# A change to a kernel

A Trainium2 kernel in raw Bass. Each change is traced through the code before it is run; then its result is given, and at the end why.

## The inputs

The reference program's inputs, by name, type and shape:

~~~text
x: float32 [8, 256, 128]
cond_1024: float32 [8, 128]
mask_BxS_ik0: int32 [8, 256]
L0_cond_norm_w: float32 [128]
L0_cond_scale_w: float32 [128, 128]
L0_cond_scale_b: float32 [128]
L0_cond_shift_w: float32 [128, 128]
L0_cond_shift_b: float32 [128]
L0_cond_qkv_w: float32 [384, 128]
L0_cond_proj_w: float32 [128, 128]
L0_cond_proj_b: float32 [128]
L0_cond_mlp_w1: float32 [1024, 128]
L0_cond_mlp_b1: float32 [1024]
L0_cond_mlp_w2: float32 [128, 512]
L0_cond_mlp_b2: float32 [128]
~~~

## The kernel

This version passes the check below. Lines that stand in the diff are not repeated here, as marked.

~~~python
from contextlib import ExitStack
import concourse.bass as bass
from concourse import mybir
F32 = mybir.dt.float32
BF16 = mybir.dt.bfloat16
I32 = mybir.dt.int32
U32 = mybir.dt.uint32
ALU = mybir.AluOpType
ACT = mybir.ActivationFunctionType
AX = mybir.AxisListType
C = 128
B, N = 8, 256
TOK = B * N
H, D = 16, 8
MLP = 4 * C
G = H // 2
CH = 512
NC = TOK // CH
BC = CH // N
KT = N // 128
VW = D + 1
EPS = 1e-6
MASKED = -float(2 ** 100)
ONES_BF16 = 0x3F803F80
RUNS = [(0, 3), (3 * D, 2), (5 * D, 1)]
ROW_MASK = 6 * D
# ... lines 27 to 32 stand in the diff
    return 2 * u + (max(u, 1) - 1) // 4
def turn_item(k):
    return min(2 * (4 * k + 5), 2 * UNITS) + k
# ... lines 36 to 42 stand in the diff
            return ctx.enter_context(nc.sbuf_tensor(name, shape, dt))
        def sem(name):
            return ctx.enter_context(nc.semaphore(name))
        x_sb = sb("x_sb", [C, TOK])
        c_sb = sb("c_sb", [C, B])
        vec = sb("vec", [C, NVEC])
        mask_sb = sb("mask_sb", [B, N], I32)
        scale_w = sb("scale_w", [C, C])
        shift_w = sb("shift_w", [C, C])
# ... lines 52 to 96 stand in the diff
        s_x = [sem(f"s_x{c}") for c in range(NC)]
        s_wa = sem("s_wa")
        s_wb = sem("s_wb")
        s_const = sem("s_const")
        s_fill = sem("s_fill")
        s_sig = sem("s_sig")
        s_cond = sem("s_cond")
        s_small = sem("s_small")
        s_tab = sem("s_tab")
        s_sq = sem("s_sq")
        s_ss = sem("s_ss")
        s_rs = sem("s_rs")
        s_inv = sem("s_inv")
# ... lines 110 to 123 stand in the diff
        s_mp = sem("s_mp")
        s_mr = [sem(f"s_mr{i}") for i in range(2)]
        s_b = sem("s_b")
        s_e = sem("s_e")
        s_pv = sem("s_pv")
        s_od = sem("s_od")
        s_ow = [sem(f"s_ow{i}") for i in range(2)]
        s_or = [sem(f"s_or{c}") for c in range(NC)]
        s_on = sem("s_on")
        s_proj = sem("s_proj")
        s_y = sem("s_y")
        s_sq2 = sem("s_sq2")
        s_ss2 = sem("s_ss2")
        s_rs2 = sem("s_rs2")
        s_xn2 = sem("s_xn2")
        s_h2 = sem("s_h2")
        s_w1 = sem("s_w1")
        s_th = sem("s_th")
        s_silu = sem("s_silu")
        s_gated = sem("s_gated")
        s_w2 = sem("s_w2")
        s_out = sem("s_out")
        s_store = sem("s_store")
        block = ctx.enter_context(nc.Block())
        def stack_row(par, r):
# ... lines 149 to 219 stand in the diff
            sp.wait_ge(s_store, 16 * NC)
        @block.gpsimd
        def _(pool):
            nc.gpsimd.memset(mean_w[:, :], 1.0 / C).then_inc(s_const, 1)
            nc.gpsimd.memset(ident[:, :], 0.0).then_inc(s_const, 1)
            nc.gpsimd.memset(eye8[:, :], 0.0).then_inc(s_const, 1)
            pool.wait_ge(s_const, 3)
            nc.gpsimd.affine_select(out=eye8[:, :], in_=eye8[:, :], compare_op=ALU.not_equal, fill=1.0, base=0,
                                    pattern=[[-1, B]], channel_multiplier=1).then_inc(s_const, 1)
            nc.gpsimd.affine_select(out=ident[:, :], in_=ident[:, :], compare_op=ALU.not_equal, fill=1.0, base=0,
                                    pattern=[[-1, C]], channel_multiplier=1).then_inc(s_const, 1)
# ... lines 231 to 267 stand in the diff
            pe.wait_ge(s_cond, 2)
            nc.tensor.matmul(bank[:, 0, 0:B], scale_w[:, :], cond[:, :], start=True, stop=True)
            nc.tensor.matmul(bank[:, 1, 0:B], shift_w[:, :], cond[:, :], start=True, stop=True).then_inc(s_small, 1)
            pe.wait_ge(s_const, 6)
            pe.wait_ge(s_tab, 5)
            nc.tensor.matmul(bank[:, 2, 0:B], ones[:, :], any_diag[:, :], start=True, stop=True).then_inc(s_small, 1)
            def mean_square(c):
                pe.wait_ge(s_sq, c + 1)
                if c >= 2:
# ... lines 277 to 290 stand in the diff
                    pe.wait_ge(s_v_out, c)
                for t in range(CH // C):
                    mm = nc.tensor.matmul(bank[:, 7, t * C:(t + 1) * C], h[:, c % 2, t * C:(t + 1) * C],
                                          qkv_w[:, 2 * C:3 * C], start=True, stop=True)
# ... lines 295 to 309 stand in the diff
                n = turn_item(k)
                pe.wait_ge(s_ad, n - 1)
# ... lines 312 to 330 stand in the diff
                b, g = divmod(2 * q, G)
                k = q // 2
                pe.wait_ge(s_e, 2 * q + 2)
                if q == 0:
                    pe.wait_ge(s_zero, 1)
                if q % 2 == 0 and k >= 2:
                    pe.wait_ge(s_od, k - 1)
                for t in range(KT):
                    for j in range(4):
                        mm = nc.tensor.matmul(bank[32 * j:32 * j + VW, 6 + k % 2, (q % 2) * N:(q % 2 + 1) * N],
                                              v_all[:, b, t, 2 * g + j, :],
# ... lines 342 to 348 stand in the diff
            pe.wait_ge(s_const, 8)
            pe.wait_ge(s_v_out, NC)
            for u in range(UNITS):
                if u + G < UNITS:
                    query_scores(u + G)
                if u % 4 == 0 and u < UNITS - 4:
                    turn_maxima(u // 4 + 1)
# ... lines 356 to 395 stand in the diff
                act.wait_ge(s_x[c], 16)
                if c >= 2:
                    act.wait_ge(s_ss, c - 1)
                nc.scalar.activation(sq[:, c % 2, :], x_sb[:, c * CH:(c + 1) * CH], ACT.Square).then_inc(s_sq, 1)
            def power(t, exponent, s, n):
                nc.scalar.activation(t, t, ACT.Ln).then_inc(s, 1)
                act.wait_ge(s, n)
# ... lines 403 to 474 stand in the diff
            dve.wait_ge(s_tab, 3)
            nc.vector.tensor_reduce(out=any_valid[:, :], in_=valid[:, :], axis=AX.X, op=ALU.max).then_inc(s_tab, 1)
            dve.wait_ge(s_tab, 4)
            nc.vector.reciprocal(sig[:, :], sig[:, :]).then_inc(s_cond, 1)
            dve.wait_ge(s_cond, 1)
            nc.vector.tensor_tensor(cond[:, :], c_sb[:, :], sig[:, :], ALU.mult).then_inc(s_cond, 1)
            dve.wait_ge(s_const, 5)
            nc.vector.tensor_scalar(any_diag[:, :], eye8[:, :], any_valid[:, :], None, ALU.mult).then_inc(s_tab, 1)
            nc.vector.tensor_scalar(valid[:, :], valid[:, :], 1.0, -MASKED, ALU.subtract, ALU.mult).then_inc(s_cond, 1)
# ... lines 484 to 490 stand in the diff
                                    ALU.add, ALU.add).then_inc(s_tab, 1)
            dve.wait_ge(s_tab, 9)
            nc.vector.tensor_scalar(gain[:, :], gain[:, :], 0.1, 10.0, ALU.max, ALU.min).then_inc(s_tab, 1)
            dve.wait_ge(s_tab, 10)
            nc.vector.tensor_scalar(gain[:, :], gain[:, :], vec[:, V_NORM:V_NORM + 1], None, ALU.mult).then_inc(s_tab, 1)
# ... lines 496 to 502 stand in the diff
                for i in range(BC):
                    b = BC * c + i
                    if c >= 2:
# ... lines 506 to 540 stand in the diff
                    dve.wait_ge(s_mp, 2 * (k - 1))
# ... lines 542 to 577 stand in the diff
            def add_out(c):
                dve.wait_ge(s_w2, c + 1)
# ... lines 580 to 595 stand in the diff
def kernel(x, cond_1024, mask_BxS_ik0, L0_cond_norm_w, L0_cond_scale_w, L0_cond_scale_b, L0_cond_shift_w,
           L0_cond_shift_b, L0_cond_qkv_w, L0_cond_proj_w, L0_cond_proj_b, L0_cond_mlp_w1, L0_cond_mlp_b1,
           L0_cond_mlp_w2, L0_cond_mlp_b2):
    import numpy as np
    import concourse.bacc as bacc
    from concourse.bass_utils import run_bass_kernel_spmd
    def turned(a):
# ... lines 603 to 609 stand in the diff
        "mask": np.ascontiguousarray(mask_BxS_ik0),
        "vecs": turned(np.concatenate(vectors, axis=0)),
        "scale_wt": turned(L0_cond_scale_w),
        "shift_wt": turned(L0_cond_shift_w),
        "qkv_wt": turned(L0_cond_qkv_w),
        "proj_wt": turned(L0_cond_proj_w),
        "w1_t": turned(L0_cond_mlp_w1),
        "w2_t": np.ascontiguousarray(w2),
    }
    nc = bacc.Bacc("TRN2", target_bir_lowering=False, num_devices=1)
    args = [nc.dram_tensor(name, a.shape, mybir.dt.from_np(a.dtype), kind="ExternalInput").ap()
            for name, a in arrays.items()]
    out_t = nc.dram_tensor("out_t", (C, TOK), F32, kind="ExternalOutput").ap()
    build(nc, *args, out_t)
    result = run_bass_kernel_spmd(nc, [arrays], core_ids=[0]).results[0]["out_t"]
    return np.ascontiguousarray(result.T).reshape(B, N, C)
~~~

## The check

Each version is built for the chip and then run in the instruction-level simulator with its race detector on. The run must end, and the outputs must be finite and agree with the reference within bounds. A version can fail by a data race, a semaphore race, a deadlock, NaN or inf, wrong values, a read of memory that it has not written, or a refusal by the build. The simulator fills memory that was never written with NaN and refuses most reads of bytes that still belong to an earlier tile.

## Change 1, to the kernel above

~~~diff
--- before.py
+++ after.py
@@ -27,6 +27,8 @@
 ROW_MAX = ROW_MASK + 1
 HALVES = 2 * B
 UNITS = B * G
+MT = MLP // C
+LATE = 4
 V_NORM, V_SCALE_B, V_SHIFT_B, V_PROJ_B, V_B2, V_B1 = 0, 1, 2, 3, 4, 5
 NVEC = V_B1 + 2 * MLP // C
 def unit_item(u):
@@ -36,7 +38,7 @@
 def build(nc, x_t, c_t, mask, vecs, scale_wt, shift_wt, qkv_wt, proj_wt, w1_t, w2_t, out_t):
     q_parts = nc.dram_tensor("q_parts", [H, 3, D, TOK], BF16).ap()
     k_parts = nc.dram_tensor("k_parts", [H, 3, D, TOK], BF16).ap()
-    o_rows = nc.dram_tensor("o_rows", [B, H, VW, N], F32).ap()
+    o_rows = nc.dram_tensor("o_rows", [B, H, 32, N], F32).ap()
     ctx = ExitStack()
     with ctx:
         def sb(name, shape, dt=F32):
@@ -52,45 +54,44 @@
         qkv_w = sb("qkv_w", [C, 3 * C])
         proj_w = sb("proj_w", [C, C])
         w1 = sb("w1", [C, 2 * MLP])
-        w2 = sb("w2", [C, MLP // C, C])
+        w2 = sb("w2", [C, MT, C])
         mean_w = sb("mean_w", [C, C])
         ones = sb("ones", [B, C])
         ident = sb("ident", [C, C], BF16)
         eye8 = sb("eye8", [B, B])
-        ones_row = sb("ones_row", [1, G * N], BF16)
+        ones_row = sb("ones_row", [1, CH], BF16)
         sig = sb("sig", [C, B])
         cond = sb("cond", [C, B])
         gain = sb("gain", [C, B])
         shift = sb("shift", [C, B])
-        half_b1 = sb("half_b1", [C, MLP // C])
+        half_b1 = sb("half_b1", [C, MT])
         valid = sb("valid", [B, N])
         any_valid = sb("any_valid", [B, 1])
         any_diag = sb("any_diag", [B, B])
         mask_add = sb("mask_add", [B, N], BF16)
-        q_scale = sb("q_scale", [C, B])
+        any_all = sb("any_all", [C, B])
         sq = sb("sq", [C, 2, CH])
-        rs = sb("rs", [C, 2, CH])
+        rs = sb("rs", [C, NC, CH])
         xn = sb("xn", [C, 2, CH])
         h = sb("h", [C, 2, CH])
-        qk = sb("qk", [C, 2, 2, CH])
+        o_den = sb("o_den", [C, NC, CH])
         rest = sb("rest", [C, 2, 2, CH])
         parts = sb("parts", [C, 2, 2, 3, CH], BF16)
         v_all = sb("v_all", [C, B, KT, H, VW])
-        k_stack = sb("k_stack", [C, B, G, N], BF16)
-        q_stack = [sb(f"q_stack{p}", [C, B, G, N], BF16) for p in range(2)]
-        neg_max = sb("neg_max", [C, 2, G, KT])
-        max_parts = sb("max_parts", [C, 2, KT, 2, G], BF16)
+        k_stack = sb("k_stack", [C, NC, G, CH], BF16)
+        q_stack = [sb(f"q_stack{p}", [C, NC, G, CH], BF16) for p in range(2)]
+        neg_max = sb("neg_max", [C, 2, KT, 2, G // 2])
+        max_parts = sb("max_parts", [C, 2, KT, 2, 2, G // 2], BF16)
         max_rows = sb("max_rows", [2 * G, 2, N], BF16)
         p_exp = sb("p_exp", [C, 4, 2, KT, N])
         o_sb = sb("o_sb", [C, 2, CH])
         o_num = sb("o_num", [C, NC, CH])
-        o_den = qk.rearrange("p c i t -> p (c i) t")
         y = rest.rearrange("p c i t -> p (c i) t")
         sq2, rs2 = sq, parts.rearrange("p c i j t -> p (c i j t)").bitcast(F32)[:, 0:NC * CH].rearrange("p (c t) -> p c t", c=NC)
-        after_attention = p_exp.rearrange("p u r t q -> p (u r t q)").rearrange("p (s t) -> p s t", t=CH)
-        h2 = after_attention[:, 0:NC, :]
-        x1_half, th, silu = qk[:, 0, :, :], qk[:, 1, :, :], xn
-        gated = after_attention[:, NC:NC + 3, :]
+        free = k_stack[:, 0:NC - 1, :, :].rearrange("p c g t -> p (c g t)").bitcast(F32)\
+                                         .rearrange("p (s t) -> p s t", t=CH)
+        xn2 = h2 = free[:, 0:NC, :]
+        x1_half, th, gated, silu = free[:, 4:6, :], free[:, 6:8, :], free[:, 8:11, :], xn
         out_sb = o_num
         bank = ctx.enter_context(nc.psum_tensor("bank", [C, 8, CH], F32))
         s_in = sem("s_in")
@@ -110,14 +111,16 @@
         s_inv2 = sem("s_inv2")
         s_rec = sem("s_rec")
         s_xn = sem("s_xn")
+        s_mid = sem("s_mid")
         s_h = sem("s_h")
         s_qk = sem("s_qk")
         s_v = sem("s_v")
-        s_qk_out = sem("s_qk_out")
+        s_part0 = [sem("s_part0_q"), sem("s_part0_k")]
+        s_rest = [sem("s_rest_q"), sem("s_rest_k")]
         s_v_out = sem("s_v_out")
         s_split = [sem("s_split_q"), sem("s_split_k")]
         s_pw = [sem(f"s_pw{i}") for i in range(2)]
-        s_stack = [sem(f"s_stack{b}") for b in range(B)]
+        s_stack = [sem(f"s_stack{c}") for c in range(NC)]
         s_zero = sem("s_zero")
         s_a = sem("s_a")
         s_ad = sem("s_ad")
@@ -149,71 +152,54 @@
             return 64 * par + r
         @block.sync
         def _(sp):
+            sp.dma_start(x_sb[:, 0:CH], x_t[:, 0:CH]).then_inc(s_x[0], 16)
             sp.dma_start(c_sb[:, :], c_t).then_inc(s_in, 16)
             sp.dma_start(vec[:, :], vecs).then_inc(s_in, 16)
             sp.dma_start(mask_sb[:, :], mask).then_inc(s_in, 16)
-            sp.dma_start(x_sb[:, 0:CH], x_t[:, 0:CH]).then_inc(s_x[0], 16)
+            sp.dma_start(x_sb[:, CH:2 * CH], x_t[:, CH:2 * CH]).then_inc(s_x[1], 16)
             sp.dma_start(scale_w[:, :], scale_wt).then_inc(s_wa, 16)
             sp.dma_start(shift_w[:, :], shift_wt).then_inc(s_wa, 16)
             sp.dma_start(qkv_w[:, :], qkv_wt).then_inc(s_wa, 16)
-            for c in range(1, NC):
+            for c in range(2, NC):
                 sp.dma_start(x_sb[:, c * CH:(c + 1) * CH], x_t[:, c * CH:(c + 1) * CH]).then_inc(s_x[c], 16)
             sp.dma_start(proj_w[:, :], proj_wt).then_inc(s_wb, 16)
             sp.dma_start(w1[:, :], w1_t).then_inc(s_wb, 16)
             sp.dma_start(w2[:, :, :], w2_t).then_inc(s_wb, 16)
             for c in range(NC):
-                for i, (scratch, s) in enumerate(((q_parts, s_split[0]), (k_parts, s_split[1]))):
-                    sp.wait_ge(s, 4 * (c + 1))
+                for i, scratch in enumerate((q_parts, k_parts)):
+                    sp.wait_ge(s_split[i], 2 * (c + 1))
                     for j in range(3):
                         sp.dma_start(scratch[:, j, :, c * CH:(c + 1) * CH],
                                      parts[:, c % 2, i, j, :]).then_inc(s_pw[c % 2], 16)
                 sp.wait_ge(s_pw[c % 2], 96 * (c // 2 + 1))
                 if c == 0:
                     sp.wait_ge(s_tab, 6)
-                for b in range(BC * c, BC * c + BC):
-                    sp.wait_ge(s_fill, 3 * (b + 1))
-                    for par in range(2):
-                        for first, n in RUNS:
-                            for stack, scratch, j in ((k_stack, k_parts, 3 - n), (q_stack[par], q_parts, 0)):
-                                rows = scratch.rearrange("(g r) j d t -> r (j d) g t", r=2)
-                                sp.dma_start(stack[stack_row(par, first):stack_row(par, first + n * D), b, :, :],
-                                             rows[par, j * D:(j + n) * D, :, b * N:(b + 1) * N]).then_inc(s_stack[b], 16)
-                        r = stack_row(par, ROW_MASK)
-                        sp.dma_start(k_stack[r:r + 1, b, :, :],
-                                     mask_add[b:b + 1, :].unsqueeze(1).to_broadcast([1, G, N])).then_inc(s_stack[b], 16)
-                        sp.dma_start(q_stack[par][r:r + 1, b, :, :],
-                                     ones_row[:, :].rearrange("a (g t) -> a g t", g=G)).then_inc(s_stack[b], 16)
-            def rows_of_maxima(k):
-                b, half = divmod(k, 2)
-                sp.wait_ge(s_ad, turn_item(k) + 1)
-                for j in range(2):
-                    for par in range(2):
-                        r = stack_row(par, ROW_MAX + j)
-                        sp.dma_start(q_stack[par][r:r + 1, b, 4 * half:4 * half + 4, :],
-                                     max_rows[8 * j + 4 * par:8 * j + 4 * par + 4, k % 2, :]).then_inc(s_mr[k % 2], 16)
-            def store_rows(k):
+                sp.wait_ge(s_fill, 3 * (c + 1))
+                for par in range(2):
+                    for first, n in RUNS:
+                        for stack, scratch, j in ((k_stack, k_parts, 3 - n), (q_stack[par], q_parts, 0)):
+                            rows = scratch.rearrange("(g r) j d t -> r (j d) g t", r=2)
+                            sp.dma_start(stack[stack_row(par, first):stack_row(par, first + n * D), c, :, :],
+                                         rows[par, j * D:(j + n) * D, :, c * CH:(c + 1) * CH]).then_inc(s_stack[c], 16)
+                    r = stack_row(par, ROW_MASK)
+                    for i in range(BC):
+                        b = BC * c + i
+                        sp.dma_start(k_stack[r:r + 1, c, :, i * N:(i + 1) * N],
+                                     mask_add[b:b + 1, :].unsqueeze(1).to_broadcast([1, G, N])).then_inc(s_stack[c], 16)
+                    sp.dma_start(q_stack[par][r:r + 1, c, :, :],
+                                 ones_row[:, :].unsqueeze(1).to_broadcast([1, G, CH])).then_inc(s_stack[c], 16)
+            for k in range(HALVES):
                 b, half = divmod(k, 2)
                 sp.wait_ge(s_od, k + 1)
-                for j in range(4):
-                    dst = o_rows[b, 8 * half:8 * half + 8, :, :].rearrange("(q j) r t -> j r q t", j=4)
-                    sp.dma_start(dst[j], o_sb[32 * j:32 * j + VW, k % 2, :].rearrange("r (q t) -> r q t", q=2))\
-                      .then_inc(s_ow[k % 2], 16)
-            def load_channels(b):
-                for i in range(2):
-                    sp.wait_ge(s_ow[i], 64 * (b + 1))
-                c, at = divmod(b, BC)
-                sp.dma_start(o_num[:, c, at * N:(at + 1) * N], o_rows[b, :, 0:D, :]).then_inc(s_or[c], 16)
-                for i in range(H):
-                    sp.dma_start(o_den[D * i:D * (i + 1), c, at * N:(at + 1) * N],
-                                 o_rows[b, i, D:D + 1, :].to_broadcast([D, N])).then_inc(s_or[c], 16)
-            rows_of_maxima(0)
-            rows_of_maxima(1)
-            for k in range(HALVES):
-                if k + 2 < HALVES:
-                    rows_of_maxima(k + 2)
-                store_rows(k)
-                if k % 2:
-                    load_channels(k // 2)
+                dst = o_rows[b, 8 * half:8 * half + 8, :, :].rearrange("(q j) r t -> (j r) q t", j=4)
+                sp.dma_start(dst, o_sb[:, k % 2, :].rearrange("r (q t) -> r q t", q=2)).then_inc(s_ow[k % 2], 16)
+                if half:
+                    for i in range(2):
+                        sp.wait_ge(s_ow[i], 16 * (b + 1))
+                    c, at = divmod(b, BC)
+                    sp.dma_start(o_num[:, c, at * N:(at + 1) * N], o_rows[b, :, 0:D, :]).then_inc(s_or[c], 16)
+                    sp.dma_start(o_den[:, c, at * N:(at + 1) * N],
+                                 o_rows[b, :, D:D + 1, :].to_broadcast([H, D, N])).then_inc(s_or[c], 16)
             for c in range(NC):
                 sp.wait_ge(s_out, c + 1)
                 sp.dma_start(out_t[:, c * CH:(c + 1) * CH], out_sb[:, c, :]).then_inc(s_store, 16)
@@ -231,37 +217,34 @@
             nc.gpsimd.memset(ones[:, :], 1.0).then_inc(s_const, 1)
             nc.gpsimd.memset(ones_row[:, :], 1.0).then_inc(s_const, 1)
             nc.gpsimd.memset(v_all[:, :, :, :, D:VW], 1.0).then_inc(s_const, 1)
-            def fill(b):
-                words = [t[:, b, :, :].rearrange("p g t -> p (g t)").bitcast(U32) for t in (k_stack, *q_stack)]
-                nc.gpsimd.memset(words[0], ONES_BF16).then_inc(s_fill, 1)
-                nc.gpsimd.memset(words[1], 0).then_inc(s_fill, 1)
-                nc.gpsimd.memset(words[2], 0).then_inc(s_fill, 1)
+            def fill(c):
+                for stack, word in ((k_stack, ONES_BF16), (q_stack[0], 0), (q_stack[1], 0)):
+                    nc.gpsimd.memset(stack[:, c, :, :].rearrange("p g t -> p (g t)").bitcast(U32), word)\
+                      .then_inc(s_fill, 1)
+            def last_part(c):
+                pool.wait_ge(s_mid, c + 1)
+                nc.gpsimd.tensor_tensor(parts[:, c % 2, 1, 0, :], rest[:, c % 2, 1, :], parts[:, c % 2, 1, 1, :],
+                                        ALU.subtract).then_inc(s_split[1], 2)
             fill(0)
             for c in range(NC):
-                for b in range(BC * c, BC * c + BC):
-                    at = (b % BC) * N
-                    pool.wait_ge(s_xn, b + 1)
-                    if c >= 2:
-                        pool.wait_ge(s_v, c - 1)
-                    nc.gpsimd.tensor_scalar(h[:, c % 2, at:at + N], xn[:, c % 2, at:at + N], shift[:, b:b + 1], None,
-                                            ALU.add).then_inc(s_h, 1)
-                for b in range(BC * c + 1, min(BC * c + 1 + BC, B)):
-                    fill(b)
+                last_part(c)
+                if c + 1 < NC:
+                    fill(c + 1)
             for k in range(HALVES):
                 pool.wait_ge(s_ad, unit_item(4 * k + 3) + 2)
                 if k >= 2:
                     pool.wait_ge(s_a, turn_item(k - 2) + 1)
-                neg = neg_max[:, k % 2, :, :].rearrange("p g q -> p q g")
-                nc.gpsimd.tensor_copy(max_parts[:, k % 2, :, 0, :], neg).then_inc(s_mp, 1)
+                neg = neg_max[:, k % 2, :, :, :]
+                nc.gpsimd.tensor_copy(max_parts[:, k % 2, :, :, 0, :], neg).then_inc(s_mp, 1)
                 pool.wait_ge(s_mp, 2 * k + 1)
-                nc.gpsimd.tensor_tensor(max_parts[:, k % 2, :, 1, :], neg, max_parts[:, k % 2, :, 0, :],
+                nc.gpsimd.tensor_tensor(max_parts[:, k % 2, :, :, 1, :], neg, max_parts[:, k % 2, :, :, 0, :],
                                         ALU.subtract).then_inc(s_mp, 1)
-            for c in range(NC):
-                for b in range(BC * c, BC * c + BC):
-                    at = (b % BC) * N
-                    pool.wait_ge(s_xn2, b + 1)
-                    nc.gpsimd.tensor_scalar(h2[:, c, at:at + N], h2[:, c, at:at + N], shift[:, b:b + 1], None,
-                                            ALU.add).then_inc(s_h2, 1)
+                pool.wait_ge(s_ad, turn_item(k) + 1)
+                c, at = divmod(k // 2, BC)
+                for par in range(2):
+                    r = stack_row(par, ROW_MAX)
+                    pool.dma_start(q_stack[par][r:r + 2, c, 4 * (k % 2):4 * (k % 2) + 4, at * N:(at + 1) * N],
+                                   max_rows[8 * par:8 * par + 8, k % 2, :]).then_inc(s_mr[k % 2], 16)
         @block.tensor
         def _(pe):
             pe.wait_ge(s_wa, 48)
@@ -277,14 +260,11 @@
                     pe.wait_ge(s_rs, c - 1)
                 nc.tensor.matmul(bank[:, 3 + c % 2, :], mean_w[:, :], sq[:, c % 2, :],
                                  start=True, stop=True).then_inc(s_ss, 1)
-            mean_square(0)
-            for c in range(NC):
-                if c + 1 < NC:
-                    mean_square(c + 1)
+            def qkv(c):
                 pe.wait_ge(s_h, BC * (c + 1))
                 for i in range(2):
                     if c >= 1:
-                        pe.wait_ge(s_qk_out, 3 * (c - 1) + (2, 3)[i])
+                        pe.wait_ge(s_rest[i], (BC, 1)[i] * c)
                     nc.tensor.matmul(bank[:, 5 + i, :], qkv_w[:, i * C:(i + 1) * C], h[:, c % 2, :],
                                      start=True, stop=True).then_inc(s_qk, 1)
                 if c >= 1:
@@ -295,15 +275,17 @@
                 mm.then_inc(s_v, 1)
             def query_scores(u):
                 b, g = divmod(u, G)
-                if g == 0:
-                    pe.wait_ge(s_stack[b], 16 * 16)
+                c, at = b // BC, (b % BC) * N
+                if u % (BC * G) == 0:
+                    pe.wait_ge(s_stack[c], 16 * 18)
                 for par in range(2):
                     n = unit_item(u) + par
                     if n >= 2:
                         pe.wait_ge(s_ad, n - 1)
                     for t in range(KT):
                         mm = nc.tensor.matmul(bank[:, n % 2, t * N:(t + 1) * N],
-                                              q_stack[par][:, b, g, t * 128:(t + 1) * 128], k_stack[:, b, g, :],
+                                              q_stack[par][:, c, g, at + t * 128:at + (t + 1) * 128],
+                                              k_stack[:, c, g, at:at + N],
                                               start=True, stop=True)
                     mm.then_inc(s_a, 1)
             def turn_maxima(k):
@@ -312,19 +294,22 @@
                 pe.wait_ge(s_mp, 2 * (k + 1))
                 for t in range(KT):
                     mm = nc.tensor.transpose(bank[0:2 * G, n % 2, t * 64:(t + 1) * 64].bitcast(BF16),
-                                             max_parts[:, k % 2, t, :, :].rearrange("p j g -> p (j g)"), ident[:, :])
+                                             max_parts[:, k % 2, t, :, :, :].rearrange("p r j g -> p (r j g)"),
+                                             ident[:, :])
                 mm.then_inc(s_a, 1)
             def key_scores(u):
                 b, g = divmod(u, G)
+                c, at = b // BC, (b % BC) * N
                 if g % 4 == 0:
                     k = u // 4
-                    pe.wait_ge(s_mr[k % 2], 64 * (k // 2 + 1))
+                    pe.wait_ge(s_mr[k % 2], 32 * (k // 2 + 1))
                 if u >= 2:
                     pe.wait_ge(s_e, u - 1)
                 for t in range(KT):
                     for par in range(2):
                         mm = nc.tensor.matmul(bank[:, 2 + 2 * (u % 2) + par, t * N:(t + 1) * N],
-                                              k_stack[:, b, g, t * 128:(t + 1) * 128], q_stack[par][:, b, g, :],
+                                              k_stack[:, c, g, at + t * 128:at + (t + 1) * 128],
+                                              q_stack[par][:, c, g, at:at + N],
                                               start=True, stop=True)
                 mm.then_inc(s_b, 1)
             def p_times_v(q):
@@ -342,7 +327,57 @@
                                               p_exp[:, (2 * q + j // 2) % 4, j % 2, t, :],
                                               start=(t == 0), stop=(t == KT - 1), tile_position=(0, 32 * j))
                 mm.then_inc(s_pv, 1)
-            for u in range(G):
+            def project(c):
+                pe.wait_ge(s_on, c + 1)
+                if c == 0:
+                    pe.wait_ge(s_wb, 48)
+                if c == 2:
+                    pe.wait_ge(s_y, 1)
+                if c == 3:
+                    pe.wait_ge(s_rs2, 2)
+                nc.tensor.matmul(bank[:, c % 2 if c < 3 else 0, :], proj_w[:, :], o_num[:, c, :],
+                                 start=True, stop=True).then_inc(s_proj, 1)
+            def mean_square_2(c):
+                pe.wait_ge(s_sq2, c + 1)
+                if c < 2:
+                    pe.wait_ge(s_y, c + 2)
+                else:
+                    pe.wait_ge(s_rs2, 2 * c - 3)
+                nc.tensor.matmul(bank[:, (c + 1) % 2 if c < 3 else 1, :], mean_w[:, :], sq2[:, c % 2, :],
+                                 start=True, stop=True).then_inc(s_ss2, 1)
+            def mlp_in(n):
+                c, m = divmod(n, MT)
+                if m == 0:
+                    pe.wait_ge(s_h2, BC * (c + 1))
+                if n < 2:
+                    pe.wait_ge(s_e, UNITS)
+                else:
+                    pe.wait_ge(s_gated, n - 1)
+                for i in range(2):
+                    nc.tensor.matmul(bank[:, 2 + 2 * (n % 2) + i, :], w1[:, i * MLP + m * C:i * MLP + (m + 1) * C],
+                                     h2[:, c, :], start=True, stop=True).then_inc(s_w1, 1)
+            def mlp_out(n):
+                c, m = divmod(n, MT)
+                pe.wait_ge(s_gated, n + 1)
+                if n == 0:
+                    pe.wait_ge(s_od, HALVES)
+                if m == 0 and c >= 2:
+                    pe.wait_ge(s_out, c - 1)
+                mm = nc.tensor.matmul(bank[:, 6 + c % 2, :], w2[:, m, :], gated[:, n % 3, :],
+                                      start=(m == 0), stop=(m == MT - 1))
+                if m == MT - 1:
+                    mm.then_inc(s_w2, 1)
+            mean_square(0)
+            mean_square(1)
+            mean_square(2)
+            qkv(0)
+            mean_square(3)
+            qkv(1)
+            qkv(2)
+            for u in range(4):
+                query_scores(u)
+            qkv(3)
+            for u in range(4, G):
                 query_scores(u)
                 if u == 4:
                     turn_maxima(0)
@@ -356,40 +391,23 @@
                 key_scores(u)
                 if u % 2 == 0 and u >= 2:
                     p_times_v(u // 2 - 1)
+                if UNITS - G <= u < UNITS - G + 3:
+                    project(u - (UNITS - G))
+                if UNITS - G + 3 <= u < UNITS - G + 6:
+                    mean_square_2(u - (UNITS - G) - 3)
             p_times_v(UNITS // 2 - 1)
-            pe.wait_ge(s_wb, 48)
-            for c in range(NC):
-                pe.wait_ge(s_on, c + 1)
-                nc.tensor.matmul(bank[:, c, :], proj_w[:, :], o_num[:, c, :], start=True, stop=True).then_inc(s_proj, 1)
-            for c in range(NC):
-                pe.wait_ge(s_sq2, c + 1)
-                nc.tensor.matmul(bank[:, 4 + c, :], mean_w[:, :], sq2[:, c % 2, :],
-                                 start=True, stop=True).then_inc(s_ss2, 1)
-            def mlp_out(n):
-                c, m = divmod(n, MLP // C)
-                pe.wait_ge(s_gated, n + 1)
-                if m == 0 and c >= 2:
-                    pe.wait_ge(s_out, c - 1)
-                mm = nc.tensor.matmul(bank[:, 6 + c % 2, :], w2[:, m, :], gated[:, n % 3, :],
-                                      start=(m == 0), stop=(m == MLP // C - 1))
-                if m == MLP // C - 1:
-                    mm.then_inc(s_w2, 1)
-            pe.wait_ge(s_rs2, NC)
-            for n in range(NC * MLP // C):
-                c, m = divmod(n, MLP // C)
-                if m == 0:
-                    pe.wait_ge(s_h2, BC * (c + 1))
-                if n >= 3:
-                    pe.wait_ge(s_gated, n - 2)
-                nc.tensor.matmul(bank[:, 2 * (n % 3), :], w1[:, m * C:(m + 1) * C], h2[:, c, :],
-                                 start=True, stop=True).then_inc(s_w1, 1)
-                nc.tensor.matmul(bank[:, 2 * (n % 3) + 1, :], w1[:, MLP + m * C:MLP + (m + 1) * C], h2[:, c, :],
-                                 start=True, stop=True).then_inc(s_w1, 1)
+            for n in range(NC * MT):
+                mlp_in(n)
                 if n >= 1:
                     mlp_out(n - 1)
-            mlp_out(NC * MLP // C - 1)
+                if n == LATE:
+                    project(NC - 1)
+                if n == LATE + 2:
+                    mean_square_2(NC - 1)
+            mlp_out(NC * MT - 1)
         @block.scalar
         def _(act):
+            nc.scalar.preload_act_table_set("natural_log_exp_and_others")
             act.wait_ge(s_in, 48)
             nc.scalar.activation(sig[:, :], c_sb[:, :], ACT.Exp, scale=-1.0).then_inc(s_sig, 1)
             def square(c):
@@ -403,72 +421,112 @@
                 nc.scalar.activation(t, t, ACT.Exp, scale=exponent).then_inc(s, 1)
             def inverse_norm(c):
                 act.wait_ge(s_rs, c + 1)
-                power(rs[:, c % 2, :], -0.5, s_inv, 2 * c + 1)
-            square(0)
-            square(1)
-            inverse_norm(0)
-            inverse_norm(1)
-            act.wait_ge(s_tab, 7)
-            for c in range(NC):
+                power(rs[:, c, :], -0.5, s_inv, 2 * c + 1)
+            def shifted(c):
+                for b in range(BC * c, BC * c + BC):
+                    at = (b % BC) * N
+                    act.wait_ge(s_xn, b + 1)
+                    if c >= 2:
+                        act.wait_ge(s_v, c - 1)
+                    nc.scalar.activation(h[:, c % 2, at:at + N], xn[:, c % 2, at:at + N], ACT.Identity,
+                                         bias=shift[:, b:b + 1]).then_inc(s_h, 1)
+            def first_parts(c):
+                if c >= 2:
+                    act.wait_ge(s_pw[c % 2], 96 * (c // 2))
                 act.wait_ge(s_qk, 2 * c + 1)
-                if c >= 2:
-                    act.wait_ge(s_split[0], 4 * (c - 1))
                 for i in range(BC):
-                    nc.scalar.activation(qk[:, c % 2, 0, i * N:(i + 1) * N], bank[:, 5, i * N:(i + 1) * N], ACT.Copy,
-                                         scale=q_scale[:, BC * c + i:BC * c + i + 1]).then_inc(s_qk_out, 1)
+                    nc.scalar.activation(parts[:, c % 2, 0, 0, i * N:(i + 1) * N], bank[:, 5, i * N:(i + 1) * N],
+                                         ACT.Copy, scale=any_all[:, BC * c + i:BC * c + i + 1]).then_inc(s_part0[0], 1)
                 act.wait_ge(s_qk, 2 * c + 2)
-                if c >= 2:
-                    act.wait_ge(s_split[1], 4 * (c - 1))
-                nc.scalar.activation(qk[:, c % 2, 1, :], bank[:, 6, :], ACT.Copy).then_inc(s_qk_out, 1)
+                nc.scalar.activation(parts[:, c % 2, 1, 2, :], bank[:, 6, :], ACT.Copy).then_inc(s_part0[1], 1)
+            def values(c):
                 act.wait_ge(s_v, c + 1)
                 nc.scalar.activation(v_all[:, BC * c:BC * (c + 1), :, :, 0:D],
                                      bank[:, 7, :].rearrange("p (b t h d) -> p b t h d", b=BC, t=KT, h=H),
                                      ACT.Copy).then_inc(s_v_out, 1)
-                if c + 2 < NC:
-                    square(c + 2)
-                    inverse_norm(c + 2)
+            square(0)
+            square(1)
+            inverse_norm(0)
+            square(2)
+            act.wait_ge(s_tab, 9)
+            shifted(0)
+            inverse_norm(1)
+            square(3)
+            shifted(1)
+            first_parts(0)
+            values(0)
+            inverse_norm(2)
+            shifted(2)
+            first_parts(1)
+            values(1)
+            inverse_norm(3)
+            shifted(3)
+            for c in range(2, NC):
+                first_parts(c)
+                values(c)
             def drain_output(k):
                 act.wait_ge(s_pv, 2 * k + 2)
                 if k >= 2:
-                    act.wait_ge(s_ow[k % 2], 64 * (k // 2))
+                    act.wait_ge(s_ow[k % 2], 16 * (k // 2))
                 nc.scalar.activation(o_sb[:, k % 2, :], bank[:, 6 + k % 2, :], ACT.Copy).then_inc(s_od, 1)
             def inverse_sum(c):
-                act.wait_ge(s_or[c], 16 * BC * (H + 1))
+                act.wait_ge(s_or[c], 32 * BC)
                 power(o_den[:, c, :], -1.0, s_rec, 2 * c + 1)
+            def square_2(c):
+                act.wait_ge(s_y, c + 1)
+                if c >= 2:
+                    act.wait_ge(s_ss2, c - 1)
+                nc.scalar.activation(sq2[:, c % 2, :], y[:, c, :], ACT.Square).then_inc(s_sq2, 1)
+            def inverse_norm_2(c):
+                act.wait_ge(s_rs2, c + 1)
+                power(rs2[:, c, :], -0.5, s_inv2, 2 * c + 1)
+            def shifted_2(c):
+                for b in range(BC * c, BC * c + BC):
+                    at = (b % BC) * N
+                    act.wait_ge(s_xn2, b + 1)
+                    nc.scalar.activation(h2[:, c, at:at + N], xn2[:, c, at:at + N], ACT.Identity,
+                                         bias=shift[:, b:b + 1]).then_inc(s_h2, 1)
             for u in range(UNITS):
                 act.wait_ge(s_b, u + 1)
                 if u >= 4:
                     act.wait_ge(s_pv, u // 2 - 1)
                 nc.scalar.activation(p_exp[:, u % 4, :, :, :],
                                      bank[:, 2 + 2 * (u % 2):4 + 2 * (u % 2), :].rearrange("p r (t q) -> p r t q", t=KT),
-                                     ACT.Exp).then_inc(s_e, 1)
+                                     ACT.Exp, scale=D ** -0.5).then_inc(s_e, 1)
                 if u % 4 == 1 and u >= 5:
                     drain_output(u // 4 - 1)
                 if u % 16 == 12 and u >= 16:
                     inverse_sum(u // 16 - 1)
+                if UNITS - 5 <= u < UNITS - 2:
+                    square_2(u - (UNITS - 5))
+                if u == UNITS - 1:
+                    inverse_norm_2(0)
             drain_output(HALVES - 1)
-            inverse_sum(NC - 1)
-            for c in range(NC):
-                act.wait_ge(s_y, c + 1)
-                if c >= 2:
-                    act.wait_ge(s_ss2, c - 1)
-                nc.scalar.activation(sq2[:, c % 2, :], y[:, c, :], ACT.Square).then_inc(s_sq2, 1)
-            for c in range(NC):
-                act.wait_ge(s_rs2, c + 1)
-                power(rs2[:, c, :], -0.5, s_inv2, 2 * c + 1)
-            for n in range(NC * MLP // C):
-                m = n % (MLP // C)
+            shifted_2(0)
+            for c in range(1, NC - 1):
+                inverse_norm_2(c)
+                shifted_2(c)
+            for n in range(NC * MT):
+                m = n % MT
                 act.wait_ge(s_w1, 2 * n + 1)
                 if n >= 2:
                     act.wait_ge(s_silu, n - 1)
-                nc.scalar.activation(x1_half[:, n % 2, :], bank[:, 2 * (n % 3), :], ACT.Identity,
+                nc.scalar.activation(x1_half[:, n % 2, :], bank[:, 2 + 2 * (n % 2), :], ACT.Identity,
                                      bias=half_b1[:, m:m + 1], scale=0.5).then_inc(s_th, 1)
-                nc.scalar.activation(th[:, n % 2, :], bank[:, 2 * (n % 3), :], ACT.Tanh,
+                nc.scalar.activation(th[:, n % 2, :], bank[:, 2 + 2 * (n % 2), :], ACT.Tanh,
                                      bias=half_b1[:, m:m + 1], scale=0.5).then_inc(s_th, 1)
+                if n == LATE - 1:
+                    inverse_sum(NC - 1)
+                if n == LATE + 1:
+                    square_2(NC - 1)
+                if n == LATE + 3:
+                    inverse_norm_2(NC - 1)
+                if n == LATE + 4:
+                    shifted_2(NC - 1)
         @block.vector
         def _(dve):
             dve.wait_ge(s_in, 48)
-            nc.vector.tensor_scalar(half_b1[:, :], vec[:, V_B1:V_B1 + MLP // C], 0.5, None, ALU.mult).then_inc(s_tab, 1)
+            nc.vector.tensor_scalar(half_b1[:, :], vec[:, V_B1:V_B1 + MT], 0.5, None, ALU.mult).then_inc(s_tab, 1)
             nc.vector.tensor_scalar(valid[:, :], mask_sb[:, :], 0.0, None, ALU.not_equal).then_inc(s_tab, 1)
             dve.wait_ge(s_sig, 1)
             nc.vector.tensor_scalar(sig[:, :], sig[:, :], 1.0, None, ALU.add).then_inc(s_tab, 1)
@@ -484,7 +542,7 @@
             dve.wait_ge(s_cond, 3)
             nc.vector.tensor_scalar(mask_add[:, :], valid[:, :], any_valid[:, :], None, ALU.mult).then_inc(s_tab, 1)
             dve.wait_ge(s_small, 2)
-            nc.vector.tensor_scalar(q_scale[:, :], bank[:, 2, 0:B], D ** -0.5, None, ALU.mult).then_inc(s_tab, 1)
+            nc.vector.tensor_copy(any_all[:, :], bank[:, 2, 0:B]).then_inc(s_tab, 1)
             nc.vector.tensor_scalar(shift[:, :], bank[:, 1, 0:B], vec[:, V_SHIFT_B:V_SHIFT_B + 1], None,
                                     ALU.add).then_inc(s_tab, 1)
             nc.vector.tensor_scalar(gain[:, :], bank[:, 0, 0:B], vec[:, V_SCALE_B:V_SCALE_B + 1], 1.0,
@@ -496,7 +554,7 @@
             dve.wait_ge(s_tab, 11)
             def guard(c):
                 dve.wait_ge(s_ss, c + 1)
-                nc.vector.tensor_scalar(rs[:, c % 2, :], bank[:, 3 + c % 2, :], EPS * EPS, None,
+                nc.vector.tensor_scalar(rs[:, c, :], bank[:, 3 + c % 2, :], EPS * EPS, None,
                                         ALU.max).then_inc(s_rs, 1)
             def norm(c):
                 dve.wait_ge(s_inv, 2 * c + 2)
@@ -506,35 +564,27 @@
                         dve.wait_ge(s_h, b - 3)
                     nc.vector.scalar_tensor_tensor(out=xn[:, c % 2, i * N:(i + 1) * N],
                                                    in0=x_sb[:, b * N:(b + 1) * N], scalar=gain[:, b:b + 1],
-                                                   in1=rs[:, c % 2, i * N:(i + 1) * N],
+                                                   in1=rs[:, c, i * N:(i + 1) * N],
                                                    op0=ALU.mult, op1=ALU.mult).then_inc(s_xn, 1)
-            def split(c, i):
-                dve.wait_ge(s_qk_out, 3 * c + 2 + i)
+            def split(c):
+                q_part, k_part, rest_q, rest_k = parts[:, c % 2, 0, :, :], parts[:, c % 2, 1, :, :], *(
+                    rest[:, c % 2, i, :] for i in range(2))
                 if c >= 2:
-                    dve.wait_ge(s_pw[c % 2], 96 * (c // 2))
-                src, r = qk[:, c % 2, i, :], rest[:, c % 2, i, :]
-                part = [parts[:, c % 2, i, (2 - j if i else j), :] for j in range(3)]
-                s, done = s_split[i], 4 * c
-                nc.vector.tensor_copy(part[0], src).then_inc(s, 1)
-                dve.wait_ge(s, done + 1)
-                nc.vector.tensor_tensor(r, src, part[0], ALU.subtract).then_inc(s, 1)
-                dve.wait_ge(s, done + 2)
-                nc.vector.tensor_copy(part[1], r).then_inc(s, 1)
-                dve.wait_ge(s, done + 3)
-                nc.vector.tensor_tensor(part[2], r, part[1], ALU.subtract).then_inc(s, 1)
-            guard(0)
-            guard(1)
-            norm(0)
-            for c in range(NC):
-                if c + 1 < NC:
-                    norm(c + 1)
-                if c + 2 < NC:
-                    guard(c + 2)
-                for i in range(2):
-                    split(c, i)
-            dve.wait_ge(s_qk_out, 3 * NC)
-            dve.wait_ge(s_v_out, NC)
-            nc.vector.memset(bank[:, 6:8, :], 0.0).then_inc(s_zero, 1)
+                    dve.wait_ge(s_split[1], 2 * (c - 1))
+                dve.wait_ge(s_part0[0], BC * (c + 1))
+                for i in range(BC):
+                    at = slice(i * N, (i + 1) * N)
+                    nc.vector.scalar_tensor_tensor(out=rest_q[:, at], in0=bank[:, 5, at],
+                                                   scalar=any_all[:, BC * c + i:BC * c + i + 1], in1=q_part[:, 0, at],
+                                                   op0=ALU.mult, op1=ALU.subtract).then_inc(s_rest[0], 1)
+                dve.wait_ge(s_part0[1], c + 1)
+                nc.vector.tensor_tensor(rest_k, bank[:, 6, :], k_part[:, 2, :], ALU.subtract).then_inc(s_rest[1], 1)
+                dve.wait_ge(s_rest[0], BC * (c + 1))
+                nc.vector.tensor_copy(q_part[:, 1, :], rest_q).then_inc(s_split[0], 1)
+                dve.wait_ge(s_rest[1], c + 1)
+                nc.vector.tensor_copy(k_part[:, 1, :], rest_k).then_inc(s_mid, 1)
+                dve.wait_ge(s_split[0], 2 * c + 1)
+                nc.vector.tensor_tensor(q_part[:, 2, :], rest_q, q_part[:, 1, :], ALU.subtract).then_inc(s_split[0], 1)
             def maxima(u):
                 k, g = divmod(u, 4)
                 if g == 0 and k >= 2:
@@ -542,36 +592,33 @@
                 for par in range(2):
                     n = unit_item(u) + par
                     dve.wait_ge(s_a, n + 1)
-                    nc.vector.tensor_reduce(out=neg_max[:, k % 2, 4 * par + g, :],
+                    nc.vector.tensor_reduce(out=neg_max[:, k % 2, :, par, g],
                                             in_=bank[:, n % 2, :].rearrange("p (t k) -> p t k", t=KT),
                                             axis=AX.X, op=ALU.max, negate=True).then_inc(s_ad, 1)
             def turned(k):
                 n = turn_item(k)
                 dve.wait_ge(s_a, n + 1)
                 if k >= 2:
-                    dve.wait_ge(s_mr[k % 2], 64 * (k // 2))
+                    dve.wait_ge(s_mr[k % 2], 32 * (k // 2))
                 nc.vector.tensor_copy(max_rows[:, k % 2, :],
                                       bank[0:2 * G, n % 2, 0:2 * 64].bitcast(BF16)).then_inc(s_ad, 1)
-            for u in range(UNITS):
-                maxima(u)
-                if u % 4 == 0 and u >= 4:
-                    turned(u // 4 - 1)
-            turned(HALVES - 1)
-            for c in range(NC):
+            def over_sum(c):
                 dve.wait_ge(s_rec, 2 * c + 2)
                 nc.vector.tensor_tensor(o_num[:, c, :], o_num[:, c, :], o_den[:, c, :], ALU.mult).then_inc(s_on, 1)
-            for c in range(NC):
+            def residual(c):
                 dve.wait_ge(s_proj, c + 1)
-                nc.vector.scalar_tensor_tensor(out=y[:, c, :], in0=bank[:, c, :], scalar=vec[:, V_PROJ_B:V_PROJ_B + 1],
+                nc.vector.scalar_tensor_tensor(out=y[:, c, :], in0=bank[:, c % 2 if c < 3 else 0, :],
+                                               scalar=vec[:, V_PROJ_B:V_PROJ_B + 1],
                                                in1=x_sb[:, c * CH:(c + 1) * CH], op0=ALU.add, op1=ALU.add).then_inc(s_y, 1)
-            for c in range(NC):
+            def guard_2(c):
                 dve.wait_ge(s_ss2, c + 1)
-                nc.vector.tensor_scalar(rs2[:, c, :], bank[:, 4 + c, :], EPS * EPS, None, ALU.max).then_inc(s_rs2, 1)
-            for c in range(NC):
+                nc.vector.tensor_scalar(rs2[:, c, :], bank[:, (c + 1) % 2 if c < 3 else 1, :], EPS * EPS, None,
+                                        ALU.max).then_inc(s_rs2, 1)
+            def norm_2(c):
                 dve.wait_ge(s_inv2, 2 * c + 2)
                 for i in range(BC):
                     b = BC * c + i
-                    nc.vector.scalar_tensor_tensor(out=h2[:, c, i * N:(i + 1) * N],
+                    nc.vector.scalar_tensor_tensor(out=xn2[:, c, i * N:(i + 1) * N],
                                                    in0=y[:, c, i * N:(i + 1) * N], scalar=gain[:, b:b + 1],
                                                    in1=rs2[:, c, i * N:(i + 1) * N],
                                                    op0=ALU.mult, op1=ALU.mult).then_inc(s_xn2, 1)
@@ -580,16 +627,53 @@
                 nc.vector.scalar_tensor_tensor(out=out_sb[:, c, :], in0=bank[:, 6 + c % 2, :],
                                                scalar=vec[:, V_B2:V_B2 + 1], in1=y[:, c, :],
                                                op0=ALU.add, op1=ALU.add).then_inc(s_out, 1)
-            for n in range(NC * MLP // C):
-                c, m = divmod(n, MLP // C)
+            guard(0)
+            guard(1)
+            norm(0)
+            guard(2)
+            norm(1)
+            split(0)
+            guard(3)
+            norm(2)
+            split(1)
+            norm(3)
+            split(2)
+            for u in range(4):
+                maxima(u)
+            split(3)
+            dve.wait_ge(s_v_out, NC)
+            nc.vector.memset(bank[:, 6:8, :], 0.0).then_inc(s_zero, 1)
+            for u in range(4, UNITS):
+                maxima(u)
+                if u % 4 == 0:
+                    turned(u // 4 - 1)
+                if u % 16 == 15 and u >= 31:
+                    over_sum(u // 16 - 1)
+            turned(HALVES - 1)
+            for c in range(3):
+                residual(c)
+            for c in range(3):
+                guard_2(c)
+            for c in range(3):
+                norm_2(c)
+            for n in range(NC * MT):
+                c, m = divmod(n, MT)
                 dve.wait_ge(s_th, 2 * n + 2)
                 nc.vector.scalar_tensor_tensor(out=silu[:, n % 2, :], in0=th[:, n % 2, :], scalar=1.0,
                                                in1=x1_half[:, n % 2, :], op0=ALU.add, op1=ALU.mult).then_inc(s_silu, 1)
                 dve.wait_ge(s_silu, n + 1)
                 dve.wait_ge(s_w1, 2 * n + 2)
-                b1 = vec[:, V_B1 + MLP // C + m:V_B1 + MLP // C + m + 1]
-                nc.vector.scalar_tensor_tensor(out=gated[:, n % 3, :], in0=bank[:, 2 * (n % 3) + 1, :], scalar=b1,
+                b1 = vec[:, V_B1 + MT + m:V_B1 + MT + m + 1]
+                nc.vector.scalar_tensor_tensor(out=gated[:, n % 3, :], in0=bank[:, 3 + 2 * (n % 2), :], scalar=b1,
                                                in1=silu[:, n % 2, :], op0=ALU.add, op1=ALU.mult).then_inc(s_gated, 1)
+                if n == LATE - 1:
+                    over_sum(NC - 1)
+                if n == LATE:
+                    residual(NC - 1)
+                if n == LATE + 2:
+                    guard_2(NC - 1)
+                if n == LATE + 3:
+                    norm_2(NC - 1)
                 if m == 0 and c >= 1:
                     add_out(c - 1)
             add_out(NC - 1)
@@ -603,7 +687,7 @@
         return np.ascontiguousarray(np.asarray(a).T)
     vectors = [np.asarray(v).reshape(-1, C) for v in
                (L0_cond_norm_w, L0_cond_scale_b, L0_cond_shift_b, L0_cond_proj_b, L0_cond_mlp_b2, L0_cond_mlp_b1)]
-    w2 = np.asarray(L0_cond_mlp_w2).T.reshape(MLP // C, C, C).transpose(1, 0, 2)
+    w2 = np.asarray(L0_cond_mlp_w2).T.reshape(MT, C, C).transpose(1, 0, 2)
     arrays = {
         "x_t": turned(np.asarray(x).reshape(TOK, C)),
         "c_t": turned(cond_1024),
~~~

### Trace

**Step 1, hunks in order.**
- Constants: MT = 4, LATE = 4.
- `o_rows` becomes 32 rows per head.
- Buffers: `any_all` replaces `q_scale`; `rs` gets NC slots; `o_den` is its own tensor; the stacks become [C, NC, G, CH]; `neg_max` and `max_parts` gain a parity axis; `xn2`, `h2`, `x1_half`, `th` and `gated` lie over `k_stack` chunks 0 to 2.
- Semaphores: `s_mid`, `s_part0`, `s_rest`, and `s_stack` per chunk.
- SP: loads reordered, stack DMAs per chunk, maxima DMAs removed, one store per half, one `o_den` DMA per batch.
- Pool: `last_part`, `fill` per chunk, maxima DMAs added, the h and h2 additions removed.
- PE: qkv interleaved with mean squares; `project` and `mean_square_2` moved into the unit loop; MLP on banks 2 to 5.
- ACT: `shifted`, `first_parts`, exp scale D ** -0.5, and the late functions.
- DVE: `split` rewritten; `over_sum` moved into the maxima loop; the rest interleaved.

**Step 2, stack layout and DMA counts.** Each parity issues 3 × 2 run DMAs, 2 mask DMAs and 1 ones DMA, which is 9, so 18 in all. `pe.wait_ge(s_stack[c], 16 * 18)` matches. One chunk of `k_stack` is 8 × 512 bf16 = 8192 bytes, or four fp32 slots of 512, so `free` has 12 slots. `gated` takes 8 to 10, inside it.

**Step 3, start of the pipeline.** Can the new order on the queues lock?
- PE: mean squares 0, 1 and 2, with number 2 needing s_rs ≥ 1 from `guard(0)`. ACT's `square(2)` needs s_ss ≥ 1, which is met.
- ACT waits s_tab ≥ 9. DVE's increments run half_b1, valid, sig, any_valid, any_diag, mask_add, any_all, shift, gain: the ninth is the first gain write, so shift and any_all are complete.
- `norm(0)` feeds `shifted(0)`, then `qkv(0)`. `guard(2)` needs s_ss ≥ 3, which requires no later DVE work. `split(0)` needs `first_parts(0)`, which follows `shifted(1)`, fed by the earlier `norm(1)`.
- `split(2)` needs `first_parts(2)`, fed by `qkv(2)`, which precedes the first query scores. `split(3)` comes after `maxima(3)`, and `qkv(3)` after `query_scores(3)`.

These orders agree on all engines.

**Step 4, split.** ACT writes part 0 and increments s_part0. DVE waits on it, reads bank 5 or 6 again and increments s_rest. PE's next write waits `pe.wait_ge(s_rest[i], (BC, 1)[i] * c)`, that is 2c and c, and so follows both readers. K's last part waits on s_mid. s_split[1] gets 2 per chunk and s_split[0] 1 + 1, matching `2 * (c + 1)`. Reuse of `parts` waits for 96 = 6 × 16 on s_pw. Each `scalar_tensor_tensor` has one PSUM tensor input, which is legal.

**Step 5, scale.** q is no longer scaled before the scores; the exp applies 8 ** -0.5 to score plus mask plus negated maximum. -2^100 times 0.354 still gives zero. any_all of 0 or 1 keeps the split exact. The mathematics is unchanged.

**Step 6, maxima rows.** The transpose flattens (r j g): row 8·par + 4·j + g. The destination [2, 4, 256] takes source [8, 256] in that order. Each k adds 32 to s_mr[k%2]; the waits `32 * (k // 2 + 1)` and `32 * (k // 2)` agree. Pool issues the DMA only after `pool.wait_ge(s_ad, turn_item(k) + 1)`, hence after `turned(k)` on DVE.

**Step 7, can the moved `over_sum` stop the DVE?** The added lines read:
`if u % 4 == 0: turned(u // 4 - 1)` and `if u % 16 == 15 and u >= 31: over_sum(u // 16 - 1)`.
At u = 4, `turned(0)` runs; at u = 28, `turned(6)`; at u = 31, `over_sum(0)`; `turned(7)` only at u = 32. So DVE meets `dve.wait_ge(s_rec, 2)` before it can execute `turned(7)`.

**Step 8, who raises s_rec.** Only `inverse_sum(0)` through `power`, with one increment for Ln and one for Exp. ACT calls it under `if u % 16 == 12 and u >= 16`, first at u = 28. That call follows `act.wait_ge(s_b, 29)` and the exp of unit 28.

s_b reaches 29 with `key_scores(28)`. There b = 3 and g = 4, so `g % 4 == 0` holds with k = 7, and PE waits `s_mr[1]` ≥ 32 × (3 + 1) = 128. Halves 1, 3 and 5 give 96. The last 32 must come from Pool's two DMAs for k = 7.

Pool waits s_ad ≥ turn_item(7) + 1. turn_item(7) = min(2 × 33, 128) + 7 = 73, so s_ad must be 74. Could `maxima` alone raise s_ad to 74? Up to `maxima(31)` there are 64 increments and `turned(0)` to `turned(6)` add 7, giving 71. The missing ones are `maxima(32)`'s two and `turned(7)`'s one, all behind `over_sum(0)` in DVE's stream.

**Step 9, the cycle.** DVE at `over_sum(0)` waits for ACT's `inverse_sum(0)`; ACT waits at unit 28 for PE's `key_scores(28)`; PE waits for Pool's DMAs of half 7; Pool waits for DVE's `maxima(32)` and `turned(7)`. The Trainium skill's architecture page gives each engine one instruction stream with semaphores between them, so DVE cannot pass its wait. Does ACT stop even before unit 28? `drain_output(5)` at u = 25 needs s_pv ≥ 12, supplied by `p_times_v(11)` at PE's u = 24, so it passes. The o_rows loads for chunk 0 also finish. Neither breaks the cycle.

**Step 10, remaining places.** `project(1)` would write bank 1 at u = 57, where s_on ≥ 2 carries no order after `turned(15)`, which reads bank 1: a possible conflict. Execution would have to pass u = 31 to reach it. At u = 47 and 63 the same cycle repeats with `turned(11)` and `turned(15)`. xn2 over `k_stack` follows `inverse_norm_2(0)`, after the last exp, hence after the last key scores.

**Step 11, weighing.** The cycle depends on no timing, only on program order and counts, and is met at unit 28 of the attention. The bank 1 conflict lies beyond it. No unordered access was found in the part that runs before. The forecast is a deadlock.

Verdict before the run: it deadlocks (chance of passing: 3 in 100).

### Result

The version deadlocked.

~~~text
DeadlockException: Deadlock detected!
simulate(): machine quiescent with 6 timeline(s) still parked — deadlock:
  Core 0: ACT waits for PE, PE waits for DVE, DVE waits for ACT.
  Core 0: ACT is stuck at I-1831 (EventSemaphore, just before kernel.py:493): s_b (Sem143) is 24 and must be >= 25. PE I-934 (Matmult, kernel.py:310) would add 1, but comes 7 instructions after I-926, where PE is stuck; 39 more instructions would add to it.
  Core 0: PE is stuck at I-926 (EventSemaphore, just before kernel.py:296): s_ad (Sem139) is 71 and must be >= 72. DVE I-2359 (TensorReduce, kernel.py:595) would add 1, but comes 2 instructions after I-2356, where DVE is stuck; 72 more instructions would add to it.
  Core 0: DVE is stuck at I-2356 (TensorTensor, kernel.py:607): s_rec (Sem118) is 0 and must be >= 2. ACT I-1849 (Activation, kernel.py:419) would add 1, but comes 12 instructions after I-1831, where ACT is stuck; 7 more instructions would add to it.
  Core 0: SP is stuck at I-197 (DMACopy, kernel.py:195): s_od (Sem146) is 5 and must be >= 6. ACT I-1838 (Activation, kernel.py:471) would add 1, but comes 5 instructions after I-1831, where ACT is stuck; 10 more instructions would add to it.
  Core 0: PL is stuck at I-346 (DMACopy, kernel.py:246): s_ad (Sem139) is 71 and must be >= 74. DVE I-2359 (TensorReduce, kernel.py:595) would add 1, but comes 2 instructions after I-2356, where DVE is stuck; 72 more instructions would add to it.
~~~

## Trying a fix

Step 9 found this cycle; the message's s_ad 71 of 72 stops PE already in `turn_maxima(7)`, unit 24. `inverse_sum` must precede that unit: u = 23, 39, 55 suffice; delaying `over_sum(2)` would starve `project(2)`. Step 10's bank 1 conflict needs `project(1)` to await s_ad 144.

~~~diff
--- before.py
+++ after.py
@@ -334,4 +334,6 @@
                 if c == 2:
                     pe.wait_ge(s_y, 1)
+                if c == 1:
+                    pe.wait_ge(s_ad, 2 * UNITS + HALVES)
                 if c == 3:
                     pe.wait_ge(s_rs2, 2)
@@ -496,5 +498,5 @@
                 if u % 4 == 1 and u >= 5:
                     drain_output(u // 4 - 1)
-                if u % 16 == 12 and u >= 16:
+                if u % 16 == 7 and u >= 16:
                     inverse_sum(u // 16 - 1)
                 if UNITS - 5 <= u < UNITS - 2:
~~~

Key scores 23, 39 and 55 precede the turn that needs `maxima(32)`, `maxima(48)` or `turned(15)`, so s_rec can rise before units 31, 47 and 63. The output loads follow drains at 17, 33 and 49. The new wait counts 128 maxima plus 16 turns; DVE reaches 144 without `project(1)`. The remaining risk is the tail, never executed so far: aliases over `k_stack` and the late chunk's order. Its counts agree on recount. Chance of passing: 85 in 100.

The patched version passed the check.

The pass confirms the move of `inverse_sum` and the tail's order; the wait on s_ad was not tested alone, and the patched version was not run on a chip. It cures both faults, leaving loads five units less before `inverse_sum`. The forecast's turn that "needs [...] `turned(15)`" is wrong: `turn_maxima(15)` needs `maxima(63)`. Delaying `over_sum(2)` starves `project(2)` only while `inverse_sum(2)` stays at unit 60.

## Why change 1 failed

The deciding rule comes from the Trainium skill's architecture page: each engine has its own instruction stream, synchronized only through semaphores. Before the change, every `over_sum` came after the whole loop of maxima and `turned(15)`, so no reduction stood behind its wait. The hang page lists unsatisfiable waits as a cause, so a chip would hang too.

Bank 1 is a separate fault: the write of `project(1)` must be ordered after `turned(15)`, which reads bytes that it overwrites, and s_on does not count `turned(15)`.

The trace in hindsight. The forecast was right. Steps 7 and 8 decided it, and both hold.

Step 9 is false in "ACT waits at unit 28 for PE's `key_scores(28)`" and "PE waits for Pool's DMAs of half 7": both engines stopped at unit 24, PE in `turn_maxima(7)`. Its claim that `drain_output(5)` "passes" is false too, since s_od stayed 5. Step 11's "met at unit 28" repeats the error.

Step 10's "the same cycle repeats with `turned(11)` and `turned(15)`" carries it on. By count, PE would stop at u = 40 in `turn_maxima(11)` (s_ad 107, needed 108, from `maxima(48)`), and at u = 58 in `project(2)`, which waits for the s_on of `over_sum(2)`; neither was run.

Step 10's bank 1 doubt is sound by the code, though no run showed it. Bank 0 was already safe for `project(0)`: `turn_maxima(15)` waits for s_mp ≥ 32, and Pool's half 15 waits for s_ad ≥ 143, which covers item 142, the last read of `maxima(63)`.

To carry over. When a consumer is moved into its own engine's pipelined loop, count what each engine has issued before the producer's trip, including work the PE prefetches ahead such as `turn_maxima`, and check that none of it needs an increment behind the new wait.
